# A change to a kernel

A Trainium2 kernel in Tile for eight cores. Each change is traced through the code before it is run; then its result is given, and at the end why.

## The inputs

From the reference program:

~~~python
kernel_name = 'mk_conv_preact_d2_conv_nchw256_f8a961'
~~~

The reference program's inputs, by name, type and shape, before any split over the cores:

~~~text
x: bfloat16 [4, 256, 64, 64]
L0_conv_Wq: bfloat16 [256, 256]
L0_conv_Wk: bfloat16 [256, 256, 2, 2]
L0_conv_Wv: bfloat16 [256, 256, 2, 2]
L0_conv_rel_h: bfloat16 [1, 8, 32, 1, 32]
L0_conv_rel_w: bfloat16 [1, 8, 32, 32, 1]
L1_conv_w_qkv: bfloat16 [768, 256]
L1_conv_b_qkv: bfloat16 [768]
L1_conv_w_pe: bfloat16 [256, 1, 7, 7]
L1_conv_b_pe: bfloat16 [256]
L1_conv_w_proj: bfloat16 [256, 256]
L1_conv_b_proj: bfloat16 [256]
~~~

## The kernel

This version passes the check below. Parts that the changes do not touch are left out, as marked.

~~~python
from collections import deque
import concourse.masks as masks
from concourse import bass, mybir
BF = mybir.dt.bfloat16
F32 = mybir.dt.float32
I32 = mybir.dt.int32
ACT = mybir.ActivationFunctionType
ALU = mybir.AluOpType
AX = mybir.AxisListType
RG = [list(range(8))]
SCALE = 32 ** -0.5
GN_EPS = 1e-5
VW = 34
PADW = 70
# ... lines 15 to 19 left out
    }
class Unit:
    def __init__(self, layer, b):
# ... lines 23 to 31 stand in the diff
        self.bg_step = self.cv_step = -1
        self.cols = 0.0
    def t(self, shape, dtype, name, bufs=1, tag=None):
        return self.sb.tile(shape, dtype, name=name, tag=tag or name, bufs=bufs)
    def bg(self, shape=(128, 512), dtype=F32):
        self.bg_step = self.step
        return self.bgp.tile(list(shape), dtype, name="bg", tag="bg")
    def mm(self, out, lhsT, rhs, start, stop, rows=128):
        n = 1
        for d in rhs.shape[1:]:
            n *= d
        self.cols += n * rows / 128
        self.nc.tensor.matmul(out, lhsT=lhsT, rhs=rhs, start=start, stop=stop)
    def tr(self, out, src):
        self.cols += 128
        self.nc.tensor.transpose(out, src, self.ident[:])
    def setup(self):
        nc, ins = self.nc, self.ins
# ... lines 50 to 54 left out
        self.turn_slot = [None]
        for p in range(1, 4):
            x = pid - self.quad0 + p
            self.turn_slot.append(slot(self.quad0 + x - (x // 4) * 4, 0, 7))
# ... lines 59 to 62 left out
        self.xs = [self.t([128, 2, 1024], BF, f"xs{b}") for b in range(2)]
        raw = self.t([128, 2 * 4 * 1400], BF, "big")
        wk = raw[:, 0:2048].rearrange("p (o c) -> p o c", o=2)
        wv = raw[:, 2048:4096].rearrange("p (o c) -> p o c", o=2)
        wq = raw[:, 4096:4608].rearrange("p (o c) -> p o c", o=2)
        wp = raw[:, 4608:5120].rearrange("p (o c) -> p o c", o=2)
        wqkv = raw[:, 5120:6656].rearrange("p (o c) -> p o c", o=6)
# ... lines 70 to 77 stand in the diff
        nc.sync.dma_start(
            out=self.relh[:],
            in_=ins["L0_conv_rel_h"].rearrange("z h d i j -> (z h d i) j").rearrange("(o p) j -> p o j", p=128),
        )
        nc.sync.dma_start(
            out=self.relw[:],
            in_=ins["L0_conv_rel_w"].rearrange("z h d i j -> (z h d) (i j)").rearrange("(o p) i -> p o i", p=128),
        )
        tiny = self.t([128, 2], F32, "tiny")
        nc.vector.memset(tiny[:], 1.0)
        nc.scalar.activation(tiny[:, 0:1], tiny[:, 1:2], ACT.Sqrt)
        self.tiny = tiny
        self.ident = self.t([128, 128], BF, "ident")
        masks.make_identity(nc, self.ident[:])
        self.G = self.t([128, 128], F32, "G")
        nc.gpsimd.memset(self.G[:], 1.0 / 32.0)
# ... lines 94 to 125 stand in the diff
        gt = self.t([128, 4], F32, "gate")
        nc.sync.dma_start(out=gt[:], in_=gate)
        self.xload(1, 0)
        self.xload(1, 1)
        nc.sync.dma_start(out=wqkv, in_=ins["L1_conv_w_qkv"].rearrange("(o p) c -> p o c", p=128))
        nc.sync.dma_start(out=wp, in_=ins["L1_conv_w_proj"].rearrange("(o p) c -> p o c", p=128))
        self.bqkv16 = self.t([128, 3, 2], BF, "bqkv16")
        self.bmisc16 = self.t([128, 2, 2], BF, "bmisc16")
        self.wst = self.t([128, 8, 2, 7], BF, "wst")
        nc.gpsimd.memset(self.wst[:], 0.0)
    def load_small(self):
        nc, ins = self.nc, self.ins
        for h in range(8):
            nc.sync.dma_start(
                out=self.bqkv16[32 * (h % 4) : 32 * (h % 4) + 32, :, h // 4],
                in_=ins["L1_conv_b_qkv"][96 * h : 96 * h + 96].rearrange("(t d) -> d t", t=3),
            )
        nc.sync.dma_start(out=self.bmisc16[:, 0, :], in_=ins["L1_conv_b_pe"].rearrange("(o p) -> p o", p=128))
        nc.sync.dma_start(out=self.bmisc16[:, 1, :], in_=ins["L1_conv_b_proj"].rearrange("(o p) -> p o", p=128))
        wpe = ins["L1_conv_w_pe"].rearrange("(j c) z y x -> c (j z) y x", c=32)
# ... lines 146 to 152 stand in the diff
            in_=self.ins["x"][b, c * 128 : (c + 1) * 128].rearrange("p h w -> p (h w)"),
        )
    def setup_l1(self):
        nc = self.nc
        wqkv, wp = self.raw
        def qkvw(cc):
            def f():
                bank = self.bg((128, 1024), BF)
                for o in range(6):
                    self.tr(bank[:, o * 128 : o * 128 + 128], wqkv[:, o, cc * 128 : cc * 128 + 128])
                nc.vector.tensor_copy(
                    self.WqkvT[:, cc].rearrange("p t (h d) -> p t h d", d=32),
                    bank[:, 0:768].rearrange("p (h t d) -> p t h d", t=3, d=32),
                )
            return f
        def projw():
            bank = self.bg((128, 1024), BF)
            for cc in range(2):
                for o in range(2):
                    self.tr(bank[:, cc * 256 + o * 128 : cc * 256 + o * 128 + 128], wp[:, o, cc * 128 : cc * 128 + 128])
            nc.vector.tensor_copy(self.WpT[:].rearrange("p c o -> p (c o)"), bank[:, 0:512])
        def biases():
            self.bqkv = self.t([128, 3, 2], F32, "bqkv")
            nc.vector.tensor_copy(self.bqkv[:], self.bqkv16[:])
            self.bmisc = self.t([128, 2, 2], F32, "bmisc")
            nc.vector.tensor_copy(self.bmisc[:], self.bmisc16[:])
            self.bcat = self.t([128, 2], F32, "bcat")
# ... lines 180 to 186 stand in the diff
                self.Wc[:, o, :, j, :],
                self.m32[:].unsqueeze(1).to_broadcast([128, 14, 32]),
                self.wst[:, o * 4 + j].rearrange("p g x -> p (g x)").unsqueeze(2).to_broadcast([128, 14, 32]),
                op=ALU.mult,
            )
        items = [(10, None, self.load_small), (400, "b", qkvw(0)), (400, "b", qkvw(1)), (300, "b", projw), (10, None, biases)]
        for o in range(2):
            for j in range(4):
                items += [(10, None, wc(o, j)), 1]
        self.chain(3, items, 12)
    def allgather(self, dst, src):
        with self.tc.collective(replica_groups=RG, shared_outs=[dst], sems=1) as cc:
            (recv,) = cc.sems
            cc.remote_dma_broadcast_einops(dst, src, remote_sem=recv, repeat="R p f -> S p R f")
            cc.wait_inc(recv, 16, acquire=[dst])
    def gn_stats(self, src, st=None):
# ... lines 203 to 205 left out
        given = st is not None
        if not given:
            st = self.t([128, 2, 2, 6], F32, "gst", 2)
        for c in range(2):
# ... lines 210 to 215 stand in the diff
        return sv
    def gn_gather(self, sv):
        ev = self.t([128, 8, 4], F32, "gev", 2)
        self.allgather(ev[:], sv[:].rearrange("p c s -> p (c s)"))
        return ev
    def gn_scale(self, ev, act=False):
        nc = self.nc
        red = self.t([128, 4], F32, "gred", 2)
# ... lines 224 to 231 stand in the diff
        v = self.t([128, 2], F32, "gv", 2)
        y = self.t([128, 2], F32, "gy", 2)
        a = self.t([128, 2], F32, "ga", 2)
        nb = self.t([128, 2], F32, "gnb", 2)
        nc.vector.tensor_mul(a[:], mean, mean)
        nc.vector.scalar_tensor_tensor(v[:], e2, GN_EPS, a[:], op0=ALU.add, op1=ALU.subtract)
        if act:
            nc.scalar.activation(a[:], v[:], ACT.Sqrt)
            nc.vector.reciprocal(y[:], a[:])
        else:
            ii = self.t([128, 2], I32, "gii", 2)
            nc.vector.tensor_single_scalar(ii[:], v[:].bitcast(I32), 1, op=ALU.arith_shift_right)
            nc.vector.tensor_scalar(y[:].bitcast(I32), ii[:], -1.0, 1597463007.0, ALU.mult, ALU.add)
            for _ in range(3):
                nc.vector.tensor_mul(a[:], y[:], y[:])
                nc.vector.scalar_tensor_tensor(a[:], a[:], -0.5, v[:], op0=ALU.mult, op1=ALU.mult)
                nc.vector.scalar_tensor_tensor(y[:], a[:], 1.5, y[:], op0=ALU.add, op1=ALU.mult)
# ... lines 249 to 327 stand in the diff
            self.mm(ps, WT(cc)[:, col0 : col0 + 128], xn[:, cc, half * 512 : half * 512 + 512], cc == 0, cc == 1)
        src = ps if len(out.shape) == 2 else ps.rearrange("p (r w) -> p r w", w=out.shape[-1])
        self.nc.vector.tensor_scalar(out, src, bias, None, ALU.add)
    def chain(self, prio, items, delay=0):
        self.chains.append([prio, self.seq, self.step + delay, deque(items)])
        self.seq += 1
    def allowed(self, item):
        kind = item[1]
        if kind == "b" and self.bg_step >= self.step:
            return False
        if kind == "c" and self.cv_step >= self.step:
            return False
        return len(item) < 4 or item[3]()
    def run_bg(self, budget):
        while budget > 0:
            pick = None
            for ch in sorted(self.chains, key=lambda c: (c[0], c[1])):
                while ch[3] and isinstance(ch[3][0], int) and ch[2] <= self.step:
                    ch[2] = self.step + ch[3].popleft()
                if ch[3] and ch[2] <= self.step and self.allowed(ch[3][0]):
                    pick = ch
                    break
            self.chains = [c for c in self.chains if c[3]]
            if pick is None:
                return budget
            item = pick[3].popleft()
            item[2]()
            budget -= item[0]
        return budget
    def drain_bg(self, pred):
        while pred() and self.chains:
            self.step += 1
# ... lines 360 to 393 stand in the diff
        u.done = 0
        box = {}
        u.cat = self.t([128, 2, 1024], BF, "cat", 2)
        u.have = {}
        u.ready = 0
        u.conv_left = 4
        def stats():
            box["ev"] = self.gn_gather(self.gn_stats(x1, st))
# ... lines 402 to 409 stand in the diff
        def vt(o, half):
            def f():
                dst = u.vp[:, o, :].rearrange("p (r w) -> p r w", w=PADW)[:, 3 + 8 * half : 11 + 8 * half, 3:67]
                self.proj_rows(dst, lambda cc: self.WqkvT[:, cc, 2], o * 128, box["xn"], half, self.bqkv[:, 2, o : o + 1])
# ... lines 414 to 422 stand in the diff
                    half,
                    self.bqkv[:, t, o : o + 1],
                )
                u.ready += 1
            return f
        def v(pair):
            def f():
                ps = self.bg((128, 2, 256))
                for k in range(2):
# ... lines 432 to 445 stand in the diff
            box["hev"] = ev = self.t([128, 10, 768], BF, "hev")
            nc.gpsimd.memset(ev[:, 0, :], 0.0)
            nc.gpsimd.memset(ev[:, 9, :], 0.0)
            self.allgather(ev[:, 1:9, :], send[:].rearrange("p e o f -> p (e o f)"))
        def halo_take():
            ev = box["hev"]
            for o in range(2):
                for e, slot, r0 in ((1, self.top_slot, 0), (0, self.bot_slot, 19)):
                    off = (e * 2 + o) * 192
                    nc.vector.tensor_copy(
                        vr(o)[:, r0 : r0 + 3, 3:67],
                        ev[:, bass.ds(slot, 1), off : off + 192].rearrange("p s (r w) -> p (s r) w", w=64),
                    )
        def stack(o):
# ... lines 460 to 471 stand in the diff
            def part(k0, k1):
                def f():
                    if k0 == 0:
                        bank["t"] = self.bgp.tile([128, 512], F32, name="cv", tag="cv")
                    ps = bank["t"]
                    for k in range(k0, k1):
                        g, dx = divmod(k, 7)
                        for j in range(4):
                            src = u.S[:, o, j, :].rearrange("p (r w) -> p r w", w=PADW)
                            self.mm(
                                ps[32 * j : 32 * j + 32, :].rearrange("p (r w) -> p r w", w=64),
                                self.Wc[:, o, k, j, :],
                                src[:, 8 * half + 4 * g : 8 * half + 4 * g + 8, dx : dx + 64],
                                k == 0,
                                k == 13,
                            )
                    if k1 == 14:
                        self.cv_step = self.step
                        u.conv_left -= 1
                        for qb in (2 * half, 2 * half + 1):
                            self.add_cat(u, o, qb, ps[:, (qb % 2) * 256 : (qb % 2) * 256 + 256], self.bcat[:, o : o + 1])
                return f
            return [(640, "c" if k == 0 else None, part(k, k + 2)) for k in range(0, 14, 2)]
        items = [(10, None, stats), 5, (60, "b", norm), 5]
        for t, o, half in ((1, 0, 0), (0, 0, 0), (1, 0, 1), (0, 0, 1), (1, 1, 0), (1, 1, 1), (0, 1, 0), (0, 1, 1)):
            items.append((530, "b", qk(t, o, half)))
        for pair in range(4):
            items.append((530, "b", v(pair)))
        for o in range(2):
# ... lines 501 to 510 stand in the diff
        if (o, qb) not in u.have:
            u.have[o, qb] = 1
            if bias is None:
                nc.vector.tensor_copy(dst, src)
            else:
                nc.vector.tensor_scalar(dst, src, bias, None, ALU.add)
            return
        u.have[o, qb] = 2
        if bias is None:
            nc.vector.tensor_add(dst, src, dst)
# ... lines 521 to 529 stand in the diff
            for cc in range(2):
                self.mm(
# ... lines 532 to 552 stand in the diff
        rec = self.t([128, 8], F32, "rec", 4)
        at = self.t([128, 2, 128], BF, "at", 4)
# ... lines 555 to 561 left out
        def turn():
            ps = self.bg((128, 1024), BF)
            for qc in range(2):
                self.tr(ps[:, qc * 128 : qc * 128 + 128], at[:, qc, :])
            if u.layer == 0:
                x1 = u.x1[:, o, qb * 256 : qb * 256 + 256]
                nc.vector.tensor_tensor(x1, ps[:, 0:256], self.xs[u.b][:, o, qb * 256 : qb * 256 + 256], op=ALU.add)
                nc.vector.bn_stats(out=u.st[:, o, qb, :], in_=x1)
            else:
                self.add_cat(u, o, qb, ps[:, 0:256], None)
            u.done += 1
            if u.done == 8 and u.layer == 0:
                self.prep_l1(u.next, u.x1, u.st)
        self.chain(0, [(150, "b", turn)], 1)
    def qk(self, tiles, sc):
# ... lines 577 to 587 stand in the diff
            self.acc = self.accp.tile([128, 512], F32, name="acc")
        for kk in range(2):
            for qc in range(2):
                c0 = (qc * 4 + h) * 33
# ... lines 592 to 640 stand in the diff
        A1.prev, B1.prev = None, A1
        for u in (A0, B0):
# ... lines 643 to 651 stand in the diff
        while i < len(tiles):
# ... lines 653 to 665 stand in the diff
            while pend and n < limit:
                pend.sort(key=lambda e: e[0][0])
                tl, pt, k, s0 = pend[0]
                if tl[0] != cur or s0 > self.step - 2:
                    return
                if tl[1] is A0 and tl[4] > 0 and self.step < take_v:
                    return
                pend.pop(0)
                n += 1
# ... lines 675 to 697 stand in the diff
                sc = self.sc.tile([128, 2, 512], F32, name="scB", tag="scB")
                p = self.pp.tile([128, 2, 512], BF, name="pB", tag="pB")
            self.qk(tl, sc)
            nc.scalar.activation(p[:, 0:w, :], sc[:, 0:w, :], ACT.Exp, scale=SCALE)
# ... lines 702 to 723 stand in the diff
            self.step += 1
            weighted(99)
        self.drain_bg(lambda: True)
def kernel(tc, ins, outs):
# ... lines 728 to 736 stand in the diff
~~~

## The check

Each version is built for the chip and then run in the instruction-level simulator with its race detector on. The run must end, and the outputs must be finite and agree with the reference within bounds. A version can fail by a data race, a semaphore race, a deadlock, NaN or inf, wrong values, a read of memory that it has not written, or a refusal by the build. The simulator fills memory that was never written with NaN and refuses most reads of bytes that still belong to an earlier tile. Tile gives a tile its slot at its first write; tiles of one tag take their slots in the order in which the code first writes them, while other ready work may be reordered; a deadlock over slots is found when the kernel is built. The race detector takes semaphore waits and drains, with what follows from them, as order. Queue order serves between TensorE's matmuls and transposes, except in the row-tile case below; on another engine it does not order a compute instruction's write after an earlier compute instruction's read, whatever the distance. It also counts as data races, when nothing orders them, two engines on one PSUM bank and 32-partition quadrant, reads included; two matmuls from different row tiles of one tiling mode into one bank and quadrant; and two Pool instructions in which different Q7 cores both read or both write the same 16 partitions, the cores being counted from each operand's start partition. A wait on an engine's compute instruction covers its earlier compute instructions. Most reads of SBUF or PSUM bytes last written under another tensor's name are refused, padding included.

## Change 1, to the kernel above

~~~diff
--- before.py
+++ after.py
@@ -23,9 +23,10 @@
         self.layer, self.b = layer, b
         self.K = self.q = self.V = None
 class Kernel:
-    def __init__(self, tc, ins, outs, pools):
+    def __init__(self, tc, ins, outs, sb, pp):
         self.tc, self.nc, self.ins, self.outs = tc, tc.nc, ins, outs
-        self.sb, self.pp, self.sc, self.accp, self.bgp = pools
+        self.sb, self.pp = sb, pp
+        self.out_step = 0
         self.chains = []
         self.seq = 0
         self.step = 0
@@ -70,8 +71,8 @@
         self.raw = (wqkv, wp)
         self.xload(0, 0)
         self.xload(0, 1)
+        nc.sync.dma_start(out=wq, in_=ins["L0_conv_Wq"].rearrange("(o p) c -> p o c", p=128))
         nc.sync.dma_start(out=wk, in_=ins["L0_conv_Wk"].rearrange("(o p) c a b -> p o (c a b)", p=128))
-        nc.sync.dma_start(out=wq, in_=ins["L0_conv_Wq"].rearrange("(o p) c -> p o c", p=128))
         nc.sync.dma_start(out=wv, in_=ins["L0_conv_Wv"].rearrange("(o p) c a b -> p o (c a b)", p=128))
         self.relh = self.t([128, 2, 32], BF, "relh")
         self.relw = self.t([128, 2, 8], BF, "relw")
@@ -94,32 +95,31 @@
         g3 = self.G[:].rearrange("p (b c) -> p b c", b=16)
         nc.gpsimd.affine_select(out=g3, in_=g3, compare_op=ALU.is_ge, fill=0.0, base=0, pattern=[[-8, 16], [0, 8]], channel_multiplier=1)
         nc.gpsimd.affine_select(out=g3, in_=g3, compare_op=ALU.is_ge, fill=0.0, base=7, pattern=[[8, 16], [0, 8]], channel_multiplier=-1)
-        self.WkT = self.t([128, 2, 4, 256], BF, "WkT")
-        self.WvT = self.t([128, 2, 4, 256], BF, "WvT")
+        self.WkT = [self.t([128, 4, 256], BF, f"WkT{c}") for c in range(2)]
+        self.WvT = [self.t([128, 4, 256], BF, f"WvT{c}") for c in range(2)]
         self.WqT = self.t([128, 2, 256], BF, "WqT")
         self.WpT = self.t([128, 2, 256], BF, "WpT")
         self.WqkvT = self.t([128, 2, 3, 256], BF, "WqkvT")
         sv = self.gn_stats(self.xs[0])
         ev = self.gn_gather(sv)
-        def conv_w(dst, src, bank, cc):
-            for tap in range(4):
-                for o in range(2):
-                    self.tr(
-                        bank[:, tap * 256 + o * 128 : tap * 256 + o * 128 + 128],
-                        src[:, o, :].rearrange("p (c t) -> p c t", t=4)[:, cc * 128 : cc * 128 + 128, tap],
-                    )
-            nc.scalar.copy(dst[:, cc].rearrange("p t o -> p (t o)"), bank[:, 0:1024])
-        ta = self.sc.tile([128, 3, 1024], BF, name="scA", tag="scA")
-        tb = self.sc.tile([128, 2, 1024], BF, name="scB", tag="scB")
-        conv_w(self.WkT, wk, ta[:, 0], 0)
-        conv_w(self.WkT, wk, ta[:, 1], 1)
         for cc in range(2):
             for o in range(2):
-                self.tr(ta[:, 2, cc * 256 + o * 128 : cc * 256 + o * 128 + 128], wq[:, o, cc * 128 : cc * 128 + 128])
-        nc.scalar.copy(self.WqT[:].rearrange("p c o -> p (c o)"), ta[:, 2, 0:512])
-        conv_w(self.WvT, wv, tb[:, 0], 0)
-        self.wv_rest = lambda: conv_w(self.WvT, wv, tb[:, 1], 1)
+                if cc + o == 0:
+                    ps = self.hp.tile([128, 512], BF, name="h", tag="h")
+                self.tr(ps[:, cc * 256 + o * 128 : cc * 256 + o * 128 + 128], wq[:, o, cc * 128 : cc * 128 + 128])
+        nc.scalar.copy(self.WqT[:].rearrange("p c o -> p (c o)"), ps[:])
+        self.conv_w(self.WkT, wk, [nc.scalar.copy] * 4)
+        self.wv = wv
         return ev
+    def conv_w(self, dst, src, copies):
+        for i in range(4):
+            cc, t0 = i // 2, i % 2 * 2
+            ps = self.hp.tile([128, 512], BF, name="h", tag="h")
+            for tap in (t0, t0 + 1):
+                for o in range(2):
+                    c0 = (tap - t0) * 256 + o * 128
+                    self.tr(ps[:, c0 : c0 + 128], src[:, o, :].rearrange("p (c t) -> p c t", t=4)[:, cc * 128 : cc * 128 + 128, tap])
+            copies[i](dst[cc][:, t0 : t0 + 2, :].rearrange("p t o -> p (t o)"), ps[:])
     def setup_late(self, gate):
         nc, ins = self.nc, self.ins
         wqkv, wp = self.raw
@@ -146,7 +146,7 @@
         for s in range(4):
             for g in range(2):
                 if 4 * g + s < 7:
-                    nc.sync.dma_start(out=self.wst[32 * s : 32 * s + 32, :, g, :], in_=wpe[:, :, 4 * g + s, :])
+                    nc.sync.dma_start(out=self.wst[s : s + 125 : 4, :, g, :], in_=wpe[:, :, 4 * g + s, :])
     def xload(self, b, c):
         self.nc.sync.dma_start(
             out=self.xs[b][:, c, :],
@@ -180,7 +180,7 @@
             nc.vector.tensor_add(self.bcat[:], self.bqkv[:, 2, :], self.bmisc[:, 0, :])
             self.m32 = self.t([128, 32], BF, "m32")
             with nc.allow_low_precision(reason="sum of one 1 and three 0"):
-                nc.vector.tensor_reduce(self.m32[:], self.ident[:].rearrange("p (s c) -> p c s", s=4), axis=AX.X, op=ALU.add)
+                nc.vector.tensor_reduce(self.m32[:], self.ident[:].rearrange("p (c s) -> p c s", s=4), axis=AX.X, op=ALU.add)
             self.Wc = self.t([128, 2, 14, 4, 32], BF, "Wc")
         def wc(o, j):
             return lambda: nc.vector.tensor_tensor(
@@ -210,6 +210,7 @@
             if not given:
                 for h in range(2):
                     nc.vector.bn_stats(out=st[:, c, h, :], in_=src[:, c, h * 512 : (h + 1) * 512])
+        for c in range(2):
             nc.vector.bn_aggr(out=sv[:, c, :], in_=st[:, c])
         nc.vector.tensor_mul(m2[:], sv[:, :, 0], sv[:, :, 0])
         nc.vector.tensor_add(sv[:, :, 1], sv[:, :, 1], m2[:])
@@ -224,8 +225,10 @@
         nc.vector.tensor_reduce(
             red[:], ev[:, bass.ds(self.quad0, 4), :].rearrange("p r f -> p f r"), axis=AX.X, op=ALU.add
         )
-        ps = self.bg()
+        ps = self.hp.tile([128, 512], F32, name="h", tag="h") if act else self.bg()
         nc.tensor.matmul(ps[:, 0:4], lhsT=self.G[:], rhs=red[:], start=True, stop=True)
+        if act:
+            self.conv_w(self.WvT, self.wv, [lambda d, s: self.late.append((d, s))] * 4)
         gs = self.t([128, 2, 2], F32, "ggs", 2)
         nc.vector.tensor_copy(gs[:].rearrange("p c s -> p (c s)"), ps[:, 0:4])
         mean, e2 = gs[:, :, 0], gs[:, :, 1]
@@ -249,79 +252,99 @@
         nc.vector.scalar_tensor_tensor(nb[:], mean, -1.0, y[:], op0=ALU.mult, op1=ALU.mult)
         return red, y, nb
     def gn_apply(self, src, scale, nb):
-        xn = self.t([128, 2, 1024], BF, "xn", 2)
+        xn = self.t([128, 2, 1024], BF, "xn")
         for c in range(2):
             self.nc.vector.tensor_scalar(xn[:, c, :], src[:, c, :], scale[:, c : c + 1], nb[:, c : c + 1], ALU.mult, ALU.add)
         return xn
     def gn_apply_taps(self, src, scale, nb, act=False):
         nc = self.nc
-        xt = self.t([128, 2, 4, 256], BF, "xn", 2)
+        xt = [self.t([128, 4, 256], BF, f"xt{c}", 2) for c in range(2)]
         for c in range(2):
             v = src[:, c, :].rearrange("p (i a j b) -> p a i j b", i=8, a=2, j=32, b=2)
             for a in range(2):
-                dst = xt[:, c, 2 * a : 2 * a + 2, :].rearrange("p b (i j) -> p i j b", i=8)
-                if act and c == 1:
+                dst = xt[c][:, 2 * a : 2 * a + 2, :].rearrange("p b (i j) -> p i j b", i=8)
+                if act and (c, a) == (1, 1):
                     nc.scalar.activation(dst, v[:, a], ACT.Identity, bias=nb[:, c : c + 1], scale=scale[:, c : c + 1])
                 else:
                     nc.vector.tensor_scalar(dst, v[:, a], scale[:, c : c + 1], nb[:, c : c + 1], ALU.mult, ALU.add)
         return xt
-    def l0_k(self, xt, kq, o, ps):
+    def l0_k(self, xt, u, o, ps):
         n = 0
         for cc in range(2):
             for tap in range(4):
-                self.mm(ps, self.WkT[:, cc, tap, o * 128 : o * 128 + 128], xt[:, cc, tap, :], n == 0, n == 7)
+                self.mm(ps, self.WkT[cc][:, tap, o * 128 : o * 128 + 128], xt[cc][:, tap, :], n == 0, n == 7)
                 n += 1
-        self.nc.vector.tensor_tensor(kq[:, o, :], ps, self.pos[:, o].rearrange("p i j -> p (i j)"), op=ALU.add)
-    def l0_k_send(self, u):
-        u.kev = self.t([128, 8, 512], BF, "kev", 3, "ev")
-        self.allgather(u.kev[:], u.kq[:].rearrange("p o k -> p (o k)"))
-    def l0_k_take(self, u):
-        u.K = self.t([128, 2, 1024], BF, "K", 2)
+        self.nc.vector.tensor_tensor(u.kq[o][:], ps, self.pos[o][:].rearrange("p i j -> p (i j)"), op=ALU.add)
+    def l0_send(self, u, what, o):
+        src = (u.kq, u.vq)[what][o]
+        ev = self.t([128, 8, 256], BF, "lev", 4)
+        u.ev[what, o] = ev
+        self.allgather(ev[:], src[:] if what == 0 else src[:].rearrange("p k f -> p (k f)"))
+    def l0_take(self, u, what, o):
+        ev = u.ev[what, o]
         for p in range(1, 4):
-            self.nc.vector.tensor_copy(
-                u.K[:, :, p * 256 : p * 256 + 256],
-                u.kev[:, bass.ds(self.turn_slot[p], 1), :].rearrange("p s (o k) -> p (s o) k", o=2),
-            )
-    def l0_v(self, xt, u, k, ps):
+            src = ev[:, bass.ds(self.turn_slot[p], 1), :]
+            if what == 0:
+                self.nc.vector.tensor_copy(u.K[o][:, p * 256 : p * 256 + 256], src.rearrange("p s k -> p (s k)"))
+            else:
+                self.nc.vector.tensor_copy(
+                    u.V[o][:, 2 * p : 2 * p + 2, :, 0:32], src.rearrange("p s (k h d) -> p (s k) h d", k=2, h=4)
+                )
+    def l0_v(self, xt, u, o, ps):
         n = 0
-        for cc in range(2):
-            for tap in range(4):
-                self.mm(ps, xt[:, cc, tap, k * 128 : k * 128 + 128], self.WvT[:, cc, tap, :], n == 0, n == 7)
-                n += 1
-        self.nc.vector.tensor_copy(u.vq[:, k, :], ps)
-        self.nc.vector.tensor_copy(u.V[:, k, :, 0:32], u.vq[:, k, :].rearrange("p (h d) -> p h d", h=8))
+        for k in range(2):
+            for cc in range(2):
+                for tap in range(4):
+                    self.mm(
+                        ps[:, k, :], xt[cc][:, tap, k * 128 : k * 128 + 128], self.WvT[cc][:, tap, o * 128 : o * 128 + 128],
+                        n % 8 == 0, n % 8 == 7,
+                    )
+                    n += 1
+        self.nc.vector.tensor_copy(u.vq[o][:], ps)
+        self.nc.vector.tensor_copy(u.V[o][:, 0:2, :, 0:32], u.vq[o][:].rearrange("p k (h d) -> p k h d", h=4))
     def new_v(self, u):
-        u.V = self.t([128, 8, 8, VW], BF, "V", 2)
-        self.nc.gpsimd.memset(u.V[:, :, :, 32:VW], 1.0)
-    def l0_v_send(self, u):
-        u.vev = self.t([128, 8, 512], BF, "vev", 3, "ev")
-        self.allgather(u.vev[:], u.vq[:].rearrange("p o k -> p (o k)"))
-    def l0_v_take(self, u):
-        for p in range(1, 4):
-            self.nc.vector.tensor_copy(
-                u.V[:, 2 * p : 2 * p + 2, :, 0:32],
-                u.vev[:, bass.ds(self.turn_slot[p], 1), :].rearrange("p s (k h d) -> p (s k) h d", k=2, h=8),
-            )
-    def l0_q(self, xt, u, o, a, ps, eng=None):
+        u.V = [self.t([128, 8, 4, VW], BF, f"V{o}", 2) for o in range(2)]
+        for o in range(2):
+            self.nc.gpsimd.memset(u.V[o][:, :, :, 32:VW], 1.0)
+    def l0_q(self, xt, u, o, a, ps, act=False):
         for cc in range(2):
             self.mm(
                 ps,
                 self.WqT[:, cc, o * 128 : o * 128 + 128],
-                xt[:, cc, 2 * a : 2 * a + 2, :].rearrange("p b k -> p (b k)"),
+                xt[cc][:, 2 * a : 2 * a + 2, :].rearrange("p b k -> p (b k)"),
                 cc == 0,
                 cc == 1,
             )
-        dst = u.q[:, o, :].rearrange("p (i a j b) -> p a b i j", i=8, a=2, j=32, b=2)[:, a]
+        dst = u.q[o][:].rearrange("p (i a j b) -> p a b i j", i=8, a=2, j=32, b=2)[:, a]
         src = ps.rearrange("p (b i j) -> p b i j", b=2, i=8)
-        if eng is None:
+        if act:
+            self.nc.scalar.copy(dst, src)
+        else:
             self.nc.vector.tensor_copy(dst, src)
-        else:
-            self.nc.scalar.copy(dst, src)
+    def new_qk(self, u):
+        u.q = [self.t([128, 1024], BF, f"q{o}", 2) for o in range(2)]
+        u.K = [self.t([128, 1024], BF, f"K{o}", 2) for o in range(2)]
     def new_l0(self, u):
-        u.kq = self.t([128, 2, 256], BF, "kq", 2)
-        u.vq = self.t([128, 2, 256], BF, "vq", 2)
-        u.q = self.t([128, 2, 1024], BF, "q", 2)
+        u.kq = [self.t([128, 256], BF, f"kq{o}", 2) for o in range(2)]
+        u.vq = [self.t([128, 2, 128], BF, f"vq{o}", 2) for o in range(2)]
+        u.ev = {}
         u.ready = 0
+        self.new_qk(u)
+        self.new_v(u)
+    def l0_items(self, u, box, o):
+        def k():
+            self.l0_k(box["xt"], u, o, self.bg()[:, 0:256])
+            self.l0_send(u, 0, o)
+        def v():
+            self.l0_v(box["xt"], u, o, self.bg((128, 2, 128))[:])
+            self.l0_send(u, 1, o)
+        def q(a):
+            return lambda: self.l0_q(box["xt"], u, o, a, self.bg()[:])
+        def take():
+            self.l0_take(u, 0, o)
+            self.l0_take(u, 1, o)
+            u.ready += 1
+        return [(1100, "b", k), (1100, "b", v), (530, "b", q(0)), (530, "b", q(1)), 5, (10, None, take)]
     def proj_rows(self, out, WT, col0, xn, half, bias):
         ps = self.bg()[:]
         for cc in range(2):
@@ -360,34 +383,13 @@
             self.run_bg(600)
     def prep_l0(self, u):
         box = {}
-        self.new_l0(u)
         def stats():
             box["ev"] = self.gn_gather(self.gn_stats(self.xs[u.b]))
         def norm():
             _, scale, nb = self.gn_scale(box["ev"])
             box["xt"] = self.gn_apply_taps(self.xs[u.b], scale, nb)
-            self.new_v(u)
-        def k(o):
-            return lambda: self.l0_k(box["xt"], u.kq, o, self.bg()[:, 0:256])
-        def v(k):
-            return lambda: self.l0_v(box["xt"], u, k, self.bg()[:, 0:256])
-        def q(o, a):
-            def f():
-                self.l0_q(box["xt"], u, o, a, self.bg()[:])
-                u.ready += 1
-            return f
-        def take():
-            self.l0_k_take(u)
-            self.l0_v_take(u)
-            u.ready += 1
-        self.chain(
-            1,
-            [(10, None, stats), 5, (60, "b", norm), 6, (1100, "b", k(0)), (1100, "b", k(1)), (10, None, lambda: self.l0_k_send(u))]
-            + [(1100, "b", v(0)), (1100, "b", v(1)), (10, None, lambda: self.l0_v_send(u))]
-            + [(530, "b", q(o, a)) for o in range(2) for a in range(2)]
-            + [6, (10, None, take)],
-            8,
-        )
+            self.new_l0(u)
+        self.chain(1, [(10, None, stats), 6, (60, "b", norm), 6] + self.l0_items(u, box, 0) + self.l0_items(u, box, 1), 9)
     def prep_l1(self, u, x1, st):
         nc = self.nc
         u.x1 = x1
@@ -402,8 +404,7 @@
         def norm():
             _, scale, nb = self.gn_scale(box["ev"])
             box["xn"] = self.gn_apply(x1, scale, nb)
-            u.q = self.t([128, 2, 1024], BF, "q", 2)
-            u.K = self.t([128, 2, 1024], BF, "K", 2)
+            self.new_qk(u)
             self.new_v(u)
             u.vp = self.t([128, 2, VROWS * PADW], BF, "vpad", 2)
             nc.gpsimd.memset(u.vp[:], 0.0)
@@ -414,9 +415,8 @@
             return f
         def qk(t, o, half):
             def f():
-                dst = (u.q, u.K)[t]
                 self.proj_rows(
-                    dst[:, o, half * 512 : half * 512 + 512],
+                    (u.q, u.K)[t][o][:, half * 512 : half * 512 + 512],
                     lambda cc: self.WqkvT[:, cc, t],
                     o * 128,
                     box["xn"],
@@ -432,14 +432,16 @@
                     n0 = (2 * pair + k) * 128
                     for cc in range(2):
                         self.mm(ps[:, k, :], box["xn"][:, cc, n0 : n0 + 128], self.WqkvT[:, cc, 2], cc == 0, cc == 1)
-                nc.vector.tensor_copy(
-                    u.V[:, 2 * pair : 2 * pair + 2, :, 0:32], ps[:].rearrange("p k (h d) -> p k h d", d=32)
-                )
+                for o in range(2):
+                    nc.vector.tensor_copy(
+                        u.V[o][:, 2 * pair : 2 * pair + 2, :, 0:32],
+                        ps[:, :, o * 128 : o * 128 + 128].rearrange("p k (h d) -> p k h d", d=32),
+                    )
                 u.ready += 1
             return f
         vr = lambda o: u.vp[:, o, :].rearrange("p (r w) -> p r w", w=PADW)
         def halo_send():
-            send = self.t([128, 2, 2, 192], BF, "hsend", 2)
+            send = self.t([128, 2, 2, 192], BF, "hsend")
             for o in range(2):
                 nc.vector.tensor_copy(send[:, 0, o, :].rearrange("p (r w) -> p r w", w=64), vr(o)[:, 3:6, 3:67])
                 nc.vector.tensor_copy(send[:, 1, o, :].rearrange("p (r w) -> p r w", w=64), vr(o)[:, 16:19, 3:67])
@@ -460,12 +462,8 @@
             def f():
                 if o == 0:
                     u.S = self.t([128, 2, 4, 20 * PADW], BF, "big")
-                for s in range(4):
-                    for j in range(4):
-                        nc.sync.dma_start(
-                            out=u.S[32 * s : 32 * s + 32, o, j, :],
-                            in_=u.vp[32 * j : 32 * j + 32, o, s * PADW : s * PADW + 20 * PADW],
-                        )
+                for j in range(4):
+                    nc.sync.dma_start(out=u.S[:, o, j, :], in_=self.windows(u.vp[32 * j : 32 * j + 32, o, :]))
             return f
         def conv(o, half):
             bank = {}
@@ -501,10 +499,13 @@
             for half in range(2):
                 items.append((530, "b", vt(o, half)))
         prev = u.prev
-        items += [2, (10, None, halo_send), 6, (10, None, halo_take), 1]
-        items += [(10, None, stack(0), lambda: prev is None or prev.conv_left == 0), (10, None, stack(1)), 5]
+        items += [2, (10, None, halo_send), 9, (10, None, halo_take), 1]
+        items += [(10, None, stack(0), lambda: prev is None or prev.conv_left == 0), (10, None, stack(1)), 12]
         items.append((0, None, lambda: self.chain(4, [i for half in range(2) for o in range(2) for i in conv(o, half)])))
         self.chain(1, items, 1)
+    def windows(self, src):
+        ap = [list(d) for d in src.ap]
+        return bass.AP(tensor=src.tensor, offset=src.offset, ap=[ap[0], [PADW, 4], [1, 20 * PADW]])
     def add_cat(self, u, o, qb, src, bias):
         nc = self.nc
         dst = u.cat[:, o, qb * 256 : qb * 256 + 256]
@@ -521,9 +522,15 @@
         else:
             nc.vector.scalar_tensor_tensor(dst, src, bias, dst, op0=ALU.add, op1=ALU.add)
         if all(u.have.get((c, qb)) == 2 for c in range(2)):
-            self.chain(2, [(530, "b", lambda: self.out_piece(u, qb))], 1)
-    def out_piece(self, u, qb):
-        nc = self.nc
+            box = {}
+            self.chain(
+                2,
+                [(530, "b", lambda: self.out_piece(u, qb, box), lambda: self.step >= self.out_step), 6, (10, None, lambda: self.store(u, qb, box))],
+                1,
+            )
+    def out_piece(self, u, qb, box):
+        nc = self.nc
+        self.out_step = self.step + 8
         ps = self.bg((128, 2, 256))
         ob = self.t([128, 2, 256], BF, "ob", 3)
         for oo in range(2):
@@ -532,21 +539,22 @@
                     ps[:, oo, :], self.WpT[:, cc, oo * 128 : oo * 128 + 128], u.cat[:, cc, qb * 256 : qb * 256 + 256],
                     cc == 0, cc == 1,
                 )
+        for oo in range(2):
             nc.vector.scalar_tensor_tensor(
                 ob[:, oo, :], ps[:, oo, :], self.bmisc[:, 1, oo : oo + 1], u.x1[:, oo, qb * 256 : qb * 256 + 256],
                 op0=ALU.add, op1=ALU.add,
             )
-        og = self.t([128, 8, 512], BF, "og", 3, "ev")
-        self.allgather(og[:], ob[:].rearrange("p o n -> p (o n)"))
-        def store():
-            for g in range(2):
-                for oo in range(2):
-                    dst = self.outs[0][2 * g + u.b, oo * 128 : oo * 128 + 128].rearrange("p (i r) w -> p i r w", i=4)
-                    nc.sync.dma_start(
-                        out=dst[:, :, 4 * qb : 4 * qb + 4, :].rearrange("p i r w -> p i (r w)"),
-                        in_=og[:, 4 * g : 4 * g + 4, oo * 256 : oo * 256 + 256],
-                    )
-        store()
+        box["og"] = self.t([128, 8, 512], BF, "og", 2)
+        self.allgather(box["og"][:], ob[:].rearrange("p o n -> p (o n)"))
+    def store(self, u, qb, box):
+        og = box["og"]
+        for g in range(2):
+            for oo in range(2):
+                dst = self.outs[0][2 * g + u.b, oo * 128 : oo * 128 + 128].rearrange("p (i r) w -> p i r w", i=4)
+                self.nc.sync.dma_start(
+                    out=dst[:, :, 4 * qb : 4 * qb + 4, :].rearrange("p i r w -> p i (r w)"),
+                    in_=og[:, 4 * g : 4 * g + 4, oo * 256 : oo * 256 + 256],
+                )
     def job_done(self, u, qb, o, acc):
         nc = self.nc
         a4 = acc[:, 0 : 8 * 33].rearrange("p (n f) -> p n f", f=33)
@@ -577,11 +585,11 @@
         for kk in range(2):
             for n, (j, u, qb, o, kp, h) in enumerate(tiles):
                 if u.layer == 0 and kp == 0:
-                    key = u.kq[32 * h : 32 * h + 32, o, kk * 128 : kk * 128 + 128]
+                    key = u.kq[o][32 * h : 32 * h + 32, kk * 128 : kk * 128 + 128]
                 else:
                     k0 = (2 * kp + kk) * 128
-                    key = u.K[32 * h : 32 * h + 32, o, k0 : k0 + 128]
-                self.mm(sc[:, n, kk * 256 : kk * 256 + 256], key, u.q[32 * h : 32 * h + 32, o, qb * 256 : qb * 256 + 256], True, True, rows=32)
+                    key = u.K[o][32 * h : 32 * h + 32, k0 : k0 + 128]
+                self.mm(sc[:, n, kk * 256 : kk * 256 + 256], key, u.q[o][32 * h : 32 * h + 32, qb * 256 : qb * 256 + 256], True, True, rows=32)
     def av(self, tile, p, n):
         j, u, qb, o, kp, h = tile
         if (kp, h) == (0, 0):
@@ -592,49 +600,41 @@
                 self.mm(
                     self.acc[:, c0 : c0 + 33],
                     p[:, n, kk * 256 + qc * 128 : kk * 256 + qc * 128 + 128],
-                    u.V[:, 2 * kp + kk, o * 4 + h, 0:33],
+                    u.V[o][:, 2 * kp + kk, h, 0:33],
                     (kp, h, kk, qc) == (0, 0, 0, 0),
                     (kp, h, kk, qc) == (3, 3, 1, 1),
                 )
         if (kp, h) == (3, 3):
             self.job_done(u, qb, o, self.acc)
+            self.acc = None
             return True
         return False
     def head(self, A0):
         nc = self.nc
+        self.late = []
+        self.pos = [self.t([128, 8, 32], BF, f"pos{o}") for o in range(2)]
         ev = self.setup()
         self.new_l0(A0)
-        self.new_v(A0)
-        self.pos = self.t([128, 2, 8, 32], BF, "pos")
-        self.wv_rest()
-        red, scale, nb = self.gn_scale(ev, act=True)
-        xt = self.gn_apply_taps(self.xs[0], scale, nb, act=True)
-        nc.scalar.activation(self.tiny[:, 0:1], self.tiny[:, 1:2], ACT.Exp)
-        self.setup_late(red[:])
         for o in range(2):
-            nc.vector.tensor_tensor(
-                self.pos[:, o],
+            nc.gpsimd.tensor_tensor(
+                self.pos[o][:],
                 self.relh[:, o, :].unsqueeze(1).to_broadcast([128, 8, 32]),
                 self.relw[:, o, :].unsqueeze(2).to_broadcast([128, 8, 32]),
                 op=ALU.add,
             )
-        ta = self.sc.tile([128, 3, 512], F32, name="scA", tag="scA")
-        tb = self.sc.tile([128, 2, 512], F32, name="scB", tag="scB")
-        for o in range(2):
-            self.l0_k(xt, A0.kq, o, ta[:, o, 0:256])
-        self.l0_k_send(A0)
-        for a in range(2):
-            self.l0_q(xt, A0, 0, a, tb[:, a], eng=(None, 1)[a])
-        def q1(a):
-            return lambda: self.l0_q(xt, A0, 1, a, (self.bg()[:], self.cv())[a])
-        def v(k):
-            return lambda: self.l0_v(xt, A0, k, (self.bg()[:, 0:256], self.cv()[:, 0:256])[k])
-        return [q1(0), q1(1)], [v(0), v(1), lambda: self.l0_v_send(A0)]
-    def cv(self):
-        self.cv_step = self.step
-        return self.bgp.tile([128, 512], F32, name="cv", tag="cv")[:]
+        red, scale, nb = self.gn_scale(ev, act=True)
+        nc.scalar.activation(self.tiny[:, 0:1], self.tiny[:, 1:2], ACT.Exp)
+        xt = self.gn_apply_taps(self.xs[0], scale, nb, act=True)
+        for d, s in self.late:
+            nc.scalar.copy(d, s)
+        self.setup_late(red[:])
+        h = lambda: self.hp.tile([128, 512], F32, name="h", tag="h")[:]
+        self.l0_k(xt, A0, 0, h()[:, 0:256])
+        self.l0_send(A0, 0, 0)
+        self.l0_q(xt, A0, 0, 0, h())
+        self.l0_q(xt, A0, 0, 1, h(), act=True)
+        return xt
     def run(self):
-        nc = self.nc
         units = [Unit(0, 0), Unit(0, 1), Unit(1, 0), Unit(1, 1)]
         A0, B0, A1, B1 = units
         A0.next, B0.next = A1, B1
@@ -643,9 +643,21 @@
             u.x1 = self.t([128, 2, 1024], BF, f"x1_{u.b}")
             u.st = self.t([128, 2, 4, 6], F32, f"st_{u.b}")
             u.done = 0
-        q1, vrest = self.head(A0)
-        jobs = [(u, qb, o) for u in units for qb in range(4) for o in range(2)]
-        order = [(j, kp) for j in (0, 1) for kp in (0,)] + [(j, kp) for j in (0, 1) for kp in (1, 2, 3)]
+        with self.tc.psum_pool(name="hp", bufs=8) as hp:
+            self.hp = hp
+            xt = self.head(A0)
+        with (
+            self.tc.psum_pool(name="scp", bufs=1) as self.sc,
+            self.tc.psum_pool(name="accp", bufs=1) as self.accp,
+            self.tc.psum_pool(name="bgp", bufs=1) as self.bgp,
+        ):
+            self.attention(units, xt)
+    def attention(self, units, xt):
+        nc = self.nc
+        A0, B0, A1, B1 = units
+        jobs = [(u, qb, o) for u in (A0, B0) for o in range(2) for qb in range(4)]
+        jobs += [(u, qb, o) for u in (A1, B1) for qb in range(4) for o in range(2)]
+        order = [(j, 0) for j in (0, 1)] + [(j, kp) for j in (0, 1) for kp in (1, 2, 3)]
         order += [(j, kp) for j in range(2, len(jobs)) for kp in range(4)]
         tiles = [(j,) + jobs[j] + (kp, h) for j, kp in order for h in range(4)]
         steps, i = [], 0
@@ -653,13 +665,16 @@
             w = 3 if len(steps) % 2 == 0 else 2
             steps.append(tiles[i : i + w])
             i += w
-        need = {A0: 0, B0: 5, A1: 12, B1: 12}
-        seen = {A0}
+        def need(j, u, o):
+            if u.layer:
+                return 12
+            return 0 if (u is A0 and o == 0) else o + 1
         pend = []
         cur = 0
         credit = 0.0
         deficit = 0.0
-        take_k, take_v = 3, 8
+        take_k, take_v = 2, 7
+        self.acc = None
         def weighted(limit):
             nonlocal cur
             n = 0
@@ -675,23 +690,17 @@
                 if self.av(tl, pt, k):
                     cur += 1
                     return
-        self.step = 0
+        A0.ready = 1
         for s, tl in enumerate(steps):
             self.step = s
             for e in tl:
-                if e[1] not in seen:
-                    seen.add(e[1])
-                    self.drain_bg(lambda: e[1].ready < need[e[1]])
+                if e[1].ready < need(e[0], e[1], e[3]):
+                    print("forced", s, e[1].layer, e[1].b, e[3], e[1].ready)
+                    self.drain_bg(lambda: e[1].ready < need(e[0], e[1], e[3]))
             self.step = s
-            if s == 1:
-                for f in q1:
-                    f()
-            if s == take_k:
-                self.l0_k_take(A0)
             w = len(tl)
-            wide = s % 2 == 0
             self.cols = 0.0
-            if wide:
+            if s % 2 == 0:
                 sc = self.sc.tile([128, 3, 512], F32, name="scA", tag="scA")
                 p = self.pp.tile([128, 3, 512], BF, name="pA", tag="pA")
             else:
@@ -702,22 +711,26 @@
             for n, e in enumerate(tl):
                 pend.append((e, p, n, s))
             if s == 1:
-                for f in vrest:
-                    f()
+                self.l0_v(xt, A0, 0, self.bg((128, 2, 128))[:])
+                self.l0_send(A0, 1, 0)
+                self.chain(0, self.l0_items(A0, {"xt": xt}, 1), 4)
                 self.prep_l0(B0)
                 self.setup_l1()
+            if s == take_k:
+                self.l0_take(A0, 0, 0)
             if s == take_v:
-                self.l0_v_take(A0)
+                self.l0_take(A0, 1, 0)
             weighted(8)
             dur = 51 + 426.7 * w
-            if s > take_v:
-                credit = min(credit + dur - 370 - 68 * w, 700)
-                credit = self.run_bg(credit)
+            credit = min(credit + dur - 370 - 68 * w, 700)
+            credit = self.run_bg(credit)
             deficit = max(-1500, min(1500, deficit + 0.95 * dur - self.cols))
-            if deficit > 200 and credit > 0 and s > take_v and self.bg_step < s:
-                n = int(min(512, deficit))
-                ps = self.bgp.tile([128, 512], F32, name="bg", tag="bg")
-                nc.tensor.matmul(ps[:, 0:n], lhsT=self.WqT[:, 0, 0:128], rhs=self.WkT[:, 0].rearrange("p t o -> p (t o)")[:, 0:n], start=True, stop=True)
+            if deficit > 150 and credit > 0 and self.acc is not None:
+                n = int(min(248, deficit))
+                nc.tensor.matmul(
+                    self.acc[:, 264 : 264 + n], lhsT=self.WqT[:, 0, 0:128], rhs=self.WkT[0][:, 0, 0:n], start=False, stop=False,
+                    skip_group_check=True,
+                )
                 credit -= n * 0.513
                 deficit -= n
         while pend:
@@ -728,9 +741,6 @@
     with (
         tc.sbuf_pool(name="sb", bufs=1) as sb,
         tc.sbuf_pool(name="pp", bufs=6) as pp,
-        tc.psum_pool(name="scp", bufs=1) as sc,
-        tc.psum_pool(name="accp", bufs=1) as accp,
-        tc.psum_pool(name="bgp", bufs=1) as bgp,
         tc.manual_schedule(),
     ):
-        Kernel(tc, ins, outs, (sb, pp, sc, accp, bgp)).run()
+        Kernel(tc, ins, outs, sb, pp).run()
~~~

### Trace

1. Hunks in order.
 - `__init__` takes `sb, pp` and adds `out_step`; the `wq` load moves before `wk`.
 - `WkT`, `WvT` become lists. The setup transposes go to pool `hp`, tag "h", one bank each.
 - `conv_w` becomes a method with four 512-column pieces.
 - `wst` and `m32` use partition order 4c+s.
 - `gn_stats` splits a loop. `gn_scale` uses `hp` when `act` and defers four WvT copies.
 - "xn" has one buffer; "xt0"/"xt1" have two each.
 - kq, vq, q, K, V split per o; new tag "lev", 4 buffers; `l0_items` replaces the prep items.
 - "hsend" has one buffer. `stack` uses four overlapping-window DMAs. "og" is its own tag, 2 buffers, with a delayed `store`.
 - `head`, `run`, `attention`: `hp` closes before scp, accp, bgp open. L0 jobs run o-major. Takes at steps 2 and 7. The filler matmul writes `acc` columns 264 and up.

2. `hp` slots. Does the ninth tile deadlock? wq takes slot 0, wk pieces 1-4, the G matmul 5, wv pieces 6, 7, then 0 and 1. Slots 0 and 1 wait for the WqT copy and the first WkT copy, which stand on ScalarE before the Sqrt. The G matmul precedes the wv transposes on TensorE, so statistics do not wait for them. `l0_k` and two `l0_q` take 2, 3, 4, also released by early copies. Thirteen tiles, no cycle.

3. PSUM banks. `hp` has 8 × 1. Afterwards scA 3, scB 2, acc 1, bg 1, cv 1 make 8. `late` copies are issued inside `head`, before `hp` closes.

4. Window layout. `ap[0], [PADW, 4], [1, 20 * PADW]` gives 32 × 4 × 1400 elements, so row 4c+s holds channel c shifted by s rows; the destination is 128 × 1400. `wst[s : s + 125 : 4]` for s = 3 gives 3, 7, ..., 127, which is 32 rows. `"p (c s) -> p c s"` sums the identity over s with p = 4c+s, matching. The last window reads to 3·70 + 1400 = 1610 = 23 rows, the reach of the removed code. The partition step stays in dim 0, and a repeated source is permitted. Values agree.

5. First steps. Tiles per step are 3, 2, 3, so steps 0-2 hold kp 0 of jobs 0 and 1, both o = 0. They read `kq[0]` and both halves of `q[0]`, written in `head`. Step 3 starts kp 1; `l0_take(A0, 0, 0)` was issued at step 2. AV starts at step 2; V[0] blocks 0-1 were written at step 1 and the ones column by the memset. AV with kp > 0 waits for step 7, where the V take precedes `weighted`. Every read follows its writer.

6. p buffers. At step 7 seven tiles pop, at step 8 three, at step 9 two, ending job 0. Step 2's pA lives until step 10, when pA of steps 0, 2, 4, 6, 8, 10 fill six buffers. Step 0's pA was already consumed, so step 12 is served.

7. Filler into `acc`. Can `start=False` read NaN or spoil the sums? The first AV of each job has start=True, which by the Trainium skill's PSUM page clears the whole bank's written bits on the quadrants it covers, here all. The filler then overwrites columns 264-511 and later adds there; AV uses 0-263. With n ≤ 248 the end is 512. `self.acc = None` after `job_done` stops fillers once VectorE reads that bank, and the last AV stands behind every filler on TensorE. Closed.

8. Readiness. A0 starts at 1; its o = 1 take makes 2, needed at job 4, about step 25. The items start at step 5 and cost 3270 plus a five-step pause, at roughly 577 per step. B0 needs 1 then 2, each given by its take. The setup_l1 chain costs about 1200 and ends long before A1.

9. "lev" and "og". The fifth "lev" tile is B0's first K, sent after A0's step-2 take. For "og", `out_step` spaces pieces by 8; the store is ready 6 steps after its piece and has the lower sequence number, so two pieces on, the store is issued first. Single "xn" and "hsend" are rewritten by B1 well after A1's chain has issued its readers.

10. SBUF space. Growth: xn+xt 12288 against 8192 (+4096); lev 16384 + og 16384 against ev 24576 (+8192); hsend -1536. That is +10752 bytes per partition, so the total must be formed.
 - xs 8192, big 22400, WkT 4096, WvT 4096, WqT 1024, WpT 1024, WqkvT 3072: 43904.
 - G 512, ident 256, relh 128, relw 32: 44832.
 - q 8192, K 8192, V 4 × 2176 = 8704: 69920.
 - vpad at 23 rows 2 × 6440 = 12880, cat 8192: 90992.
 - hev 15360, x1 2 × 8192: 122736.
 - Wc 7168: 129904.
 - pA 6 × 3072, pB 6 × 2048: 160624.
 - ob 3072, lev 16384, og 16384: 196464.
 - xt 8192, xn 4096, kq 2048, vq 2048, pos 1024: 213872.
 - hsend 1536, at 2048: 217456. wst, statistics and biases add to this.

11. Limit. The Trainium skill's SBUF page gives 224 KiB less a 16 KiB descriptor scratch, about 208 KiB = 212992 bytes. The total exceeds this by at least 4464 bytes. Is the count inflated? Taking away 10752 gives 206704 plus small tiles for the passing version, which lies under 212992, so the count and the limit are consistent with that pass. VROWS is not printed, but 23 rows is the least the windows need. Each tag reserves its buffers for the whole `sb` pool, and `pp` is open beside it. Only a smaller scratch would make room, and the printed lines set none.

12. Other operand checks. The `pos` add moves to GpSimd with SBUF operands only. The odd-partition stride of `wst` is used only by DMA. Both are legal.

13. Weighing. The schedule, accumulation and layout close; the riskiest of those, the filler in `acc`, is closed by the start=True matmul and `self.acc = None`. The space total is independent of schedule and met first, at the build. The forecast is a refusal for lack of SBUF, with doubt about the exact scratch reservation.

Verdict before the run: the build refuses it (chance of passing: 39 in 100).

### Result

The version passed the check.

## Why change 1 passed

A near version was refused by the build:

~~~text
ValueError: Not enough space for pool "pp" with 30 kb per partition, max_allocated=0 in MemoryType.SB. There was 25.9375 kb per partition left
Pool allocated at kernel.py:879
~~~

From that version to this one:

~~~diff
--- before.py
+++ after.py
@@ -147,5 +147,5 @@
             for g in range(2):
                 if 4 * g + s < 7:
-                    nc.sync.dma_start(out=self.wst[32 * s : 32 * s + 32, :, g, :], in_=wpe[:, :, 4 * g + s, :])
+                    nc.sync.dma_start(out=self.wst[s : s + 125 : 4, :, g, :], in_=wpe[:, :, 4 * g + s, :])
     def xload(self, b, c):
         self.nc.sync.dma_start(
@@ -181,5 +181,5 @@
             self.m32 = self.t([128, 32], BF, "m32")
             with nc.allow_low_precision(reason="sum of one 1 and three 0"):
-                nc.vector.tensor_reduce(self.m32[:], self.ident[:].rearrange("p (s c) -> p c s", s=4), axis=AX.X, op=ALU.add)
+                nc.vector.tensor_reduce(self.m32[:], self.ident[:].rearrange("p (c s) -> p c s", s=4), axis=AX.X, op=ALU.add)
             self.Wc = self.t([128, 2, 14, 4, 32], BF, "Wc")
         def wc(o, j):
@@ -253,5 +253,5 @@
         return red, y, nb
     def gn_apply(self, src, scale, nb):
-        xn = self.t([128, 2, 1024], BF, "xn", 2)
+        xn = self.t([128, 2, 1024], BF, "xn")
         for c in range(2):
             self.nc.vector.tensor_scalar(xn[:, c, :], src[:, c, :], scale[:, c : c + 1], nb[:, c : c + 1], ALU.mult, ALU.add)
@@ -442,5 +442,5 @@
         vr = lambda o: u.vp[:, o, :].rearrange("p (r w) -> p r w", w=PADW)
         def halo_send():
-            send = self.t([128, 2, 2, 192], BF, "hsend", 2)
+            send = self.t([128, 2, 2, 192], BF, "hsend")
             for o in range(2):
                 nc.vector.tensor_copy(send[:, 0, o, :].rearrange("p (r w) -> p r w", w=64), vr(o)[:, 3:6, 3:67])
@@ -463,9 +463,6 @@
                 if o == 0:
                     u.S = self.t([128, 2, 4, 20 * PADW], BF, "big")
-                for s in range(4):
-                    nc.sync.dma_start(
-                        out=u.S[32 * s : 32 * s + 32, o, :, :],
-                        in_=u.vp[:, o, s * PADW : s * PADW + 20 * PADW].rearrange("(j c) f -> c j f", j=4),
-                    )
+                for j in range(4):
+                    nc.sync.dma_start(out=u.S[:, o, j, :], in_=self.windows(u.vp[32 * j : 32 * j + 32, o, :]))
             return f
         def conv(o, half):
@@ -507,4 +504,7 @@
         items.append((0, None, lambda: self.chain(4, [i for half in range(2) for o in range(2) for i in conv(o, half)])))
         self.chain(1, items, 1)
+    def windows(self, src):
+        ap = [list(d) for d in src.ap]
+        return bass.AP(tensor=src.tensor, offset=src.offset, ap=[ap[0], [PADW, 4], [1, 20 * PADW]])
     def add_cat(self, u, o, qb, src, bias):
         nc = self.nc
~~~

SBUF space is where this could most easily have broken. The near version's message says `pp` needs 30 KiB per partition and 25.9375 KiB was left, a shortage of 4.0625 KiB or 4160 bytes.

Of the differing lines, two shrink a reservation. `xn = self.t([128, 2, 1024], BF, "xn")` drops a buffer of 2·1024·2 = 4096 bytes. `send = self.t([128, 2, 2, 192], BF, "hsend")` drops one of 768·2 = 1536 bytes. Together they free 5632 bytes, so 1472 remain. The `xn` line alone would have left the pool 64 bytes short, so both are needed.

The rule comes from the message: a pool must fit in what the pools before it leave. `self.t` reserves `bufs` slots per tag.

On the SBUF page's figure of about 208 KiB, this puts `sb` plus `pp` at about 211,400 bytes. The printed tiles agree once the residuals are counted as bf16: `u.x1 = self.t([128, 2, 1024], BF, f"x1_{u.b}")`.

One buffer suffices for these tags, as the pass shows: the second L1 unit writes them only after the first unit's matmuls and halo broadcast have been issued. A pass in the simulator settles nothing about a chip.

The trace in hindsight. Step 10 went wrong at "x1 2 × 8192". It took the residual as fp32, but the printed line is `u.x1 = self.t([128, 2, 1024], BF, f"x1_{u.b}")`: 4096 bytes each, 8192 for both. The 217456 becomes 209264, which leaves about 3,600 bytes under about 208 KiB for the small tiles; the near message implies they take about 2,100.

Step 11's cross-check could not catch this. It took the change's growth off the same inflated sum and found 206704 "plus small tiles" below the limit; the message implies about 200,600 for the passing version. The stated excess of 4464 bytes was smaller than the error. The growth of 10752 bytes was right.

To carry over. When a change adds buffers close to the SBUF limit, take each tile's dtype from its own allocation line before summing bytes. Do not accept a cross-check that merely subtracts the growth from the same sum.
